# A change to a kernel

A Trainium2 kernel in raw Bass. Each change is traced through the code before it is run; then its result is given, and at the end why.

## The inputs

From the reference program:

~~~python
kernel_name = 'mk_xattn_ffn_d1_seqx_r4_ef2cb3'
~~~

The reference program's inputs, by name, type and shape:

~~~text
x: float32 [16, 256, 512]
fside_S2_0: float32 [256]
ctx_2048: float32 [16, 256, 512]
L0_xattn_k: float32 [32, 512]
L0_ffn_gate_w: float32 [64, 512]
L0_ffn_gate_up_proj: float32 [64, 512, 384]
L0_ffn_down_proj: float32 [64, 192, 512]
L0_ffn_shared_gate_w: float32 [384, 512]
L0_ffn_shared_up_w: float32 [384, 512]
L0_ffn_shared_down_w: float32 [512, 384]
~~~

## The kernel

This version passes the check below. Parts that the changes do not touch are left out, as marked.

~~~python
from contextlib import ExitStack
import numpy as np
import concourse.bass as bass
from concourse import mybir
F32 = mybir.dt.float32
F32R = mybir.dt.float32r
BF16 = mybir.dt.bfloat16
I32 = mybir.dt.int32
U32 = mybir.dt.uint32
ALU = mybir.AluOpType
ACT = mybir.ActivationFunctionType
AX = mybir.AxisListType
P = 128
B, D, L = 16, 256, 512
NH = 8
NT = D // NH
T = B * D
NC = L // P
E, K, CAP = 64, 6, 128
I = 192
SI = 2 * I
IH = I // 2
KVC = B * NH * NH
# ... lines 24 to 30 left out
NW = 4
NG = 8
NY = 4
def build(nc, x, skip, ctx_in, k, gate_w, gate_up, down, sh_gate, sh_up, sh_down,
# ... lines 35 to 37 left out
    filters = nc.dram_tensor("filters", [NT, 3, L + P], F32, kind="Internal").ap()
    with ExitStack() as stack:
        def sb(name, shape, dt=F32):
            return stack.enter_context(nc.sbuf_tensor(name, shape, dt))
        def ps(name, banks=1):
            return stack.enter_context(nc.psum_tensor(name, [P, banks * 512], F32))
        def sem(name):
            return stack.enter_context(nc.semaphore(name))
        sq = sb("sq", [P, 2, P])
        ident, same_b = sq[:, 0, :], sq[:, 1, :]
        ident16 = sb("ident16", [P, P], BF16)
        slot_c = sb("slot_c", [P, 1])
        eps = sb("eps", [P, 1])
        zeros = sb("zeros", [P, LP])
        gate_in = sb("gate_in", [E, L])
        gateT = sb("gateT", [P, NC, E])
        ring = sb("ring", [P, NW, NC * SI + 2 * L])
        stage = sb("stage", [P, NG, LP])
        xt, ct, v, x1 = (stage[:, 2 * n:2 * n + 2, 0:L] for n in range(4))
        gr = sb("gr", [P, 2, L])
# ... lines 58 to 72 stand in the diff
        kparts = [kv[0:NT, 0, part, NC - 1, 0:L + P] for part in range(2)]
        o = sb("o", [P, 2, NC, P])
        xr = sb("xr", [P, 2, L])
        xn = sb("xn", [P, 2, L])
        xT = sb("xT", [P, 2, NC, P])
        mean1, var1, sd1, rs1, nb1 = sb("mean1", [P, 1]), sb("var1", [P, 1]), sb("sd1", [P, 1]), sb("rs1", [P, 1]), sb("nb1", [P, 1])
        st2, mv2, sd2, rs2, nb2 = sb("st2", [P, 6]), sb("mv2", [P, 2]), sb("sd2", [P, 1]), sb("rs2", [P, 1]), sb("nb2", [P, 1])
        m8 = sb("m8", [P, 8])
        sc = sb("sc", [P, E + 2])
        s6 = sb("s6", [P, 8])
        marked = sb("marked", [P, E + 2])
        s8 = sb("s8", [P, 8])
        sc_all = sb("sc_all", [P, NT, E])
        mask = sb("mask", [P, NT, E], BF16)
        sums, rinv = sb("sums", [P, NT]), sb("rinv", [P, NT])
        tok = sb("tok", [P, E])
        idx_i = sb("idx_i", [P, E], I32)
        n_gu, n_d = NC * 2 * SI, SI // P * L
        sh_gu = split[:, 0:2 * n_gu].rearrange("p (a c n) -> p a c n", a=2, c=NC)
        sh_d = split[:, 2 * n_gu:2 * (n_gu + n_d)].rearrange("p (a c n) -> p a c n", a=2, c=SI // P)
        at = 2 * (n_gu + n_d)
        xTs = split[:, at:at + 4 * L].rearrange("p (s a c n) -> p s a c n", s=2, a=2, c=NC)
        hTs = split[:, at + 4 * L:at + 4 * L + 4 * SI].rearrange("p (s a c n) -> p s a c n", s=2, a=2, c=SI // P)
        c_d = split[0:IH, 0:8 * L].rearrange("p (s a c n) -> p s a c n", s=2, a=2, c=2)
        sg = vT[:].rearrange("p s c n -> p s (c n)")[:, :, 0:SI]
        hid = cT[:].rearrange("p s c n -> p s (c n)")[:, :, 0:SI]
        y = o[:].rearrange("p s c n -> p s (c n)")
        place = z[:].rearrange("p s n -> p (s n)")
        firsts, both, chosen = w[:, 1, 0:CAP], w[0:E, 1, 0:2 * CAP], w[0:E, 0, 0:CAP]
        xg = [stage[:, g, :] for g in range(NG)]
        eo = [y[:, 0, :], y[:, 1, :], w[:, 0, :], w[:, 1, :]]
        YY = [ps(f"Y{n}", 2) for n in range(2)]
        Y = [YY[n // 2][:, n % 2 * 512:(n % 2 + 1) * 512] for n in range(4)]
        TA, TB, OT, DX = ps("TA"), ps("TB"), ps("OT"), ps("DX")
        DN = [OT, DX]
        k_in, consts_in, small_in = sem("k_in"), sem("consts_in"), sem("small_in")
        gate_w_in, sh_gu_in, sh_down_in = sem("gate_w_in"), sem("sh_gu_in"), sem("sh_down_in")
        dve_setup, k_turned, k_high, k_low, filters_out, pads_out = sem("dve_setup"), sem("k_turned"), sem("k_high"), sem("k_low"), sem("filters_out"), sem("pads_out")
        dve_turn, pool_turn = sem("dve_turn"), sem("pool_turn")
        w_ps, w_sb = sem("w_ps"), sem("w_sb")
        tile_in, filter_in, g_ready = [sem("tile_in0"), sem("tile_in1")], sem("filter_in"), sem("g_ready")
# ... lines 114 to 125 stand in the diff
        max_ready, sc_ready, s8_ready = sem("max_ready"), sem("sc_ready"), sem("s8_ready")
        sc_kept, s6_ready = sem("sc_kept"), sem("s6_ready")
        sc_setup, marked_ready, mask_ready = sem("sc_setup"), sem("marked_ready"), sem("mask_ready")
        exp_ready, sums_ready, rinv_ready = sem("exp_ready"), sem("sums_ready"), sem("rinv_ready")
        prob_ready, prob_out, order_in = sem("prob_ready"), sem("prob_out"), sem("order_in")
        place_ps, place_sb, first_ready, first_cut = sem("place_ps"), sem("place_sb"), sem("first_ready"), sem("first_cut")
        half_in, chosen_ready, chosen_cut, chosen_ps = sem("half_in"), sem("chosen_ready"), sem("chosen_cut"), sem("chosen_ps")
        pad_ready, tok_ready = sem("pad_ready"), sem("tok_ready")
        b_xn_in, b_x1_in = [sem("b_xn_in0"), sem("b_xn_in1")], [sem("b_x1_in0"), sem("b_x1_in1")]
        b_xT_ps, b_xT_sb, gate_ps, up_ps = sem("b_xT_ps"), sem("b_xT_sb"), sem("gate_ps"), sem("up_ps")
        b_silu, b_hid, b_hT_ps, b_hT_sb, b_down = sem("b_silu"), sem("b_hid"), sem("b_hT_ps"), sem("b_hT_sb"), sem("b_down")
        y_ready, y_out = sem("y_ready"), [sem("y_out0"), sem("y_out1")]
        idx_ready = sem("idx_ready")
        weights_in = [sem(f"weights_in{r}") for r in range(NW)]
        gathered = [sem(f"gathered{r}") for r in range(NG)]
        c_xT_ps, c_xT_sb, c_gu, c_silu = sem("c_xT_ps"), sem("c_xT_sb"), sem("c_gu"), sem("c_silu")
        c_hid, c_hT_ps, c_hT_sb, c_down = sem("c_hid"), sem("c_hT_ps"), sem("c_hT_sb"), sem("c_down")
        c_hT_lo, c_d_high, c_d_low = sem("c_hT_lo"), sem("c_d_high"), sem("c_d_low")
        eo_ready, added = sem("eo_ready"), sem("added")
        def rows(dram, h):
            return dram.rearrange("(b h i) l -> h b i l", b=B, i=NH)[h]
        def landed(n, s, each):
            return (n - s) * (each // 2) + each
        def among(n, *numbers):
            return isinstance(n, int) and n in numbers
        x_f = x.rearrange("b d l -> (b d) l")
        c_f = ctx_in.rearrange("b d l -> (b d) l")
        skip_v = skip.rearrange("(h i) -> h i", i=NH)
        n_up = SI // P
        def weights(sp, e, r):
            sp.dma_start(ring[:, r, 0:NC * SI],
                         gate_up[e].rearrange("(p c) n -> p (c n)", p=P)).then_inc(weights_in[r], 16)
            sp.dma_start(ring[0:IH, r, NC * SI:],
                         down[e].rearrange("(p c) n -> p (c n)", p=IH)).then_inc(weights_in[r], 16)
        turn_bank = [TB, DX, TB, TB, Y[0], Y[1], TB, Y[2], Y[3], TB, Y[3]]
        n_turn = 2 * NC + n_up
        def shared_part(n):
            if n < 2 * NC:
                c, g = n // 2, n % 2
                return sh_gu[:, :, c, g * SI:(g + 1) * SI], turn_bank[n][:, 0:SI]
            return sh_d[:, :, n - 2 * NC, :], turn_bank[n][:, :]
        block = stack.enter_context(nc.Block())
        @block.sync
        def _(sp):
            def load_rows(h, s):
                sp.dma_start(xt[:, s, :], rows(x_f, h)).then_inc(tile_in[s], 16)
                sp.dma_start(ct[:, s, :], rows(c_f, h)).then_inc(tile_in[s], 16)
            def load_filter(h):
                parts, whole = filters[h, 0, 0:L], filters[h, 2, L - P:L]
                sp.dma_start(gr[:], bass.AP(parts.tensor, parts.offset, [[1, P], [L + P, 2], [1, L]])).then_inc(filter_in, 16)
# ... lines 176 to 188 stand in the diff
                sp.dma_start(filters[:, part, :], kparts[part].bitcast(F32)).then_inc(filters_out, 16)
            sp.dma_start(filters[:, 2, :], kpad).then_inc(filters_out, 16)
            load_rows(1, 1)
            sp.dma_start(slot_c[:], c_slot).then_inc(small_in, 16)
            sp.wait_ge(filters_out, 48)
            load_filter(0)
            sp.wait_ge(dve_setup, 3)
            sp.dma_start(xn_rows[T:T + CAP, :], zeros[:]).then_inc(pads_out, 16)
            sp.dma_start(out[T:T + CAP, :], zeros[:, 0:L]).then_inc(pads_out, 16)
            sp.dma_start(ring[:, 0, 0:n_up * L].rearrange("p (a l) -> p a l", a=n_up),
                         sh_gate.rearrange("(a p) l -> p a l", p=P)).then_inc(sh_gu_in, 16)
            sp.dma_start(ring[:, 1, 0:n_up * L].rearrange("p (a l) -> p a l", a=n_up),
                         sh_up.rearrange("(a p) l -> p a l", p=P)).then_inc(sh_gu_in, 16)
            sp.dma_start(ring[:, 2, 0:NC * SI].rearrange("p (a i) -> p a i", a=NC),
                         sh_down.rearrange("(a p) i -> p a i", p=P)).then_inc(sh_down_in, 16)
            def store(h, s):
                sp.wait_ge(x1_ready, h + 1)
# ... lines 206 to 215 stand in the diff
                    load_filter(h + 1)
                if not among(h, NT - 3, NT - 2, NT - 1):
# ... lines 218 to 223 stand in the diff
            iteration(2, 0)
            with sp.Fori(0, 13) as i:
                iteration(i * 2 + 3, 1)
                iteration(i * 2 + 4, 0)
            for h in range(NT - 3, NT):
                iteration(h, h % 2)
            def b_load_xn(t, s):
                if among(t, 0, 1):
                    sp.wait_ge(xT_ps, NT - 1 + t)
                    sp.wait_ge(xn_out[s], NT // 2 * 16)
                else:
                    sp.wait_ge(b_xT_ps, t - 1)
                sp.dma_start(xn[:, s, :], rows(xn_rows[0:T, 0:L], t)).then_inc(b_xn_in[s], 16)
            def b_load_x1(t, s):
                sp.wait_ge(x1_out[s], landed(t, s, 16))
                sp.dma_start(xr[:, s, :], rows(x1_rows, t)).then_inc(b_x1_in[s], 16)
            def b_store(t, s):
                sp.wait_ge(y_ready, t + 1)
                sp.dma_start(rows(out[0:T, :], t), y[:, s, :]).then_inc(y_out[s], 16)
# ... lines 243 to 257 left out
            sp.wait_ge(o_done, NC * NT)
# ... lines 259 to 262 left out
            for b in range(B):
                sp.dma_start(xn_rows[b * D:(b + 1) * D, L:].rearrange("(h j) e -> j h e", j=NH),
                             sc_all[b * NH:(b + 1) * NH, :, :]).then_inc(prob_out, 16)
# ... lines 266 to 283 left out
                    sp.wait_ge(c_down, i * NW + r + 1)
                    weights(sp, i * NW + r + NW, r)
        @block.tensor
        def _(pe):
            pe.wait_ge(consts_in, 16)
            pe.wait_ge(gate_w_in, 16)
            for c in range(NC):
                last = pe.transpose(Y[0][:, c * E:(c + 1) * E], gate_in[:, c::NC], ident[0:E, 0:E])
            last.then_inc(w_ps, 1)
            def transposes(h, s):
                pe.wait_ge(v_ready, h + 1)
                for c in range(NC):
                    last = pe.transpose(TA[:, c * P:(c + 1) * P], v[:, s, c * P:(c + 1) * P], ident)
                last.then_inc(vT_ps, 1)
# ... lines 298 to 306 stand in the diff
                    if c == 0:
                        pe.wait_ge(g_ready, h + 1)
                    if c < NC - 1:
                        pe.wait_ge(kv_ready, h * (NC - 1) + c + 1)
                    else:
                        pe.wait_ge(kvp_ready, h * NC + NC)
                    if not (among(h, 0) and c < 2):
                        pe.wait_ge(z_done, u - 1)
                n = slice(half * 512, (half + 1) * 512)
                y = YY[c % 2][:, n]
                for a in range(min(c, NC - 2) + 1):
                    high, low = (toep[:, s, part, (c - a) * P:(c - a + 1) * P] for part in range(2))
                    pe.matmul(y, high, kv[:, s, 0, a, n], start=(a == 0), stop=False)
                    pe.matmul(y, high, kv[:, s, 1, a, n], start=False, stop=False)
                    last = pe.matmul(y, low, kv[:, s, 0, a, n], start=False, stop=(a == c))
                if c == NC - 1:
                    last = pe.matmul(y, toep0[:, s, :], kv3[s][:, n], start=False, stop=True)
# ... lines 324 to 330 stand in the diff
            def turn_xn(h, s):
                pe.wait_ge(xn_ready, h + 1)
                for c in range(NC):
                    last = pe.transpose(TA[:, c * P:(c + 1) * P], xn[:, s, c * P:(c + 1) * P], ident)
                last.then_inc(xT_ps, 1)
            def router(h, s):
                pe.wait_ge(xT_sb, h + 1)
                for c in range(NC):
                    last = pe.matmul(DX[:, 0:E], xT[:, s, c, :], gateT[:, c, :], start=(c == 0), stop=(c == NC - 1))
                last.then_inc(logit_ps, 1)
            def turn_weights(n):
                if n == 0:
# ... lines 343 to 349 stand in the diff
                    pe.wait_ge(z_done, NC * NT)
                else:
                    before = max(m for m in range(n) if turn_bank[m] is turn_bank[n])
                    pe.wait_ge(sh_lo, before + 1)
                if n < 2 * NC:
                    c, g = n // 2, n % 2
                    pe.wait_ge(sh_gu_in, 32)
                    for a in range(n_up):
                        last = pe.transpose(turn_bank[n][:, a * P:(a + 1) * P],
                                            ring[:, g, a * L + c:(a + 1) * L:NC], ident)
                else:
                    a = n - 2 * NC
                    pe.wait_ge(sh_down_in, 16)
                    for c in range(NC):
                        last = pe.transpose(turn_bank[n][:, c * P:(c + 1) * P],
                                            ring[:, 2, c * SI + a * P:c * SI + (a + 1) * P], ident)
                last.then_inc(w_ps, 1)
            def iteration(h, s):
                conv(h, s, 0, 0)
                conv(h, s, 0, 1)
                if not among(h, NT - 1):
                    pe.wait_ge(vT_sb, h + 1)
# ... lines 372 to 378 stand in the diff
                conv(h, s, 1, 0)
                conv(h, s, 1, 1)
                if not among(h, 0):
                    turn_o(h - 1, 1 - s)
                if among(h, NT - 1):
                    turn_weights(1)
                conv(h, s, 2, 0)
                conv(h, s, 2, 1)
                if among(h, NT - 1):
                    turn_weights(2)
                conv(h, s, 3, 0)
                if not among(h, 0):
                    if not among(h, NT - 1):
                        pe.wait_ge(vT_sb, h + 2)
                    turn_xn(h - 1, 1 - s)
                if among(h, NT - 1):
# ... lines 395 to 403 stand in the diff
            pe.wait_ge(w_sb, 1)
            for h in range(3):
                iteration(h, h % 2)
            with pe.Fori(0, 13) as i:
                iteration(i * 2 + 3, 1)
                iteration(i * 2 + 4, 0)
            for h in range(NT - 3, NT):
                iteration(h, h % 2)
            def places(g):
                if g == 0:
                    pe.wait_ge(mask_ready, NT)
                    pe.wait_ge(dve_setup, 4)
                    pe.wait_ge(x1_ready, NT)
                    pe.wait_ge(sc_ready, NT)
# ... lines 418 to 424 left out
            def turn_chosen():
                pe.wait_ge(chosen_ready, NF)
                pe.wait_ge(b_hT_lo, LIST_AT - 1)
                pe.transpose(TB[:, SI:SI + E], chosen, ident[0:E, 0:E]).then_inc(chosen_ps, 1)
            def b_turn(t, s):
                pe.wait_ge(b_xn_in[s], landed(t, s, 16))
# ... lines 431 to 433 left out
            def b_half(t, s, g):
                for c in range(NC):
                    for a, b in ((0, 0), (0, 1), (1, 0)):
                        last = pe.matmul(Y[2 * s + g][:, 0:SI], xTs[:, s, a, c, :], sh_gu[:, b, c, g * SI:(g + 1) * SI],
# ... lines 438 to 482 left out
            pe.wait_ge(sc_ready, NT - 1)
# ... lines 484 to 513 left out
            def c_up(e, s, r, part):
                for c in range(2 * part, 2 * part + 2):
                    last = pe.matmul(Y[s][:, 0:SI], xT[:, s, c, :], ring[:, r, c * SI:(c + 1) * SI],
# ... lines 517 to 557 left out
                c_iteration(e, e % NG, last=(e == E - 1))
            c_turn_hid(E - 1, 1)
            pe.wait_ge(eo_ready, E - 2)
            c_out(E - 1, 1)
        @block.scalar
        def _(act):
            act.wait_ge(k_in, 16)
            act.activation(kpad[:, 0:L], z[0:NT, 0, ::-1], ACT.Copy).then_inc(k_turned, 1)
            act.wait_ge(k_turned, 1)
            act.wait_ge(dve_setup, 1)
            act.activation(kparts[0], kpad, ACT.Copy).then_inc(k_high, 1)
            def minus_mean1(h, s):
                act.wait_ge(tile_in[s], landed(h, s, 32))
                if not among(h, 0):
# ... lines 572 to 578 stand in the diff
                act.activation(v[:, s, :], xt[:, s, :], ACT.Square, bias=mean1[:, 0:1], accum_out=var1[:]).then_inc(ln1_var, 1)
            def sqrt1(h):
                act.wait_ge(ln1_var, h + 1)
                if not among(h, 0):
                    act.wait_ge(ln1_rstd, h)
                act.activation(sd1[:], var1[:], ACT.Sqrt, bias=eps[:, 0:1], scale=1.0 / L).then_inc(ln1_sd, 1)
            def apply1(h, s):
                act.wait_ge(ln1_nb, h + 1)
                act.activation(v[:, s, :], xt[:, s, :], ACT.Identity, bias=nb1[:, 0:1], scale=rs1[:, 0:1]).then_inc(v_ready, 1)
            def filter_blocks(h, s):
                act.wait_ge(filter_in, h * 32 + 32)
                if not among(h, 0, 1):
# ... lines 591 to 601 stand in the diff
                    act.wait_ge(kvp_ready, (h - 1) * NC)
                act.activation(vT[:, s, :, :].rearrange("p c n -> p (c n)"), TA[:, :], ACT.Copy).then_inc(vT_sb, 1)
                act.wait_ge(cT_ps, h + 1)
                if not among(h, 0, 1):
                    act.wait_ge(z_done, (h - 1) * NC)
                act.activation(cT[:, s, :, :].rearrange("p c n -> p (c n)"), TB[:, :], ACT.Copy).then_inc(cT_sb, 1)
            def kv_high_part(h, s, c):
                act.wait_ge(kvp_ready, h * NC + c + 1)
                if not among(h, 0, 1) and c == 0:
                    act.wait_ge(conv_done, (h - 1) * NC)
                act.activation(kv[:, s, 0, c, :], kvp[c], ACT.Copy).then_inc(kv_high, 1)
            def sqrt2(h):
                act.wait_ge(ln2_mv, h + 1)
                act.activation(sd2[:], mv2[:, 1:2], ACT.Sqrt, bias=eps[:, 0:1]).then_inc(ln2_sd, 1)
            def apply2(h, s):
                act.wait_ge(ln2_nb, h + 1)
                if not among(h, 0, 1):
                    act.wait_ge(xn_out[s], landed(h - 2, s, 16))
                act.activation(xn[:, s, :].rearrange("p (c q) -> p c q", c=NC), x1[:, s, :].rearrange("p (q c) -> p c q", c=NC),
                               ACT.Identity, bias=nb2[:, 0:1], scale=rs2[:, 0:1]).then_inc(xn_ready, 1)
            def evacuate_xn(h, s):
# ... lines 623 to 625 left out
                act.activation(xT[:, s, :, :].rearrange("p c n -> p (c n)"), TA[:, :], ACT.Copy).then_inc(xT_sb, 1)
            def keep_scores(h):
                act.wait_ge(sc_ready, h + 1)
                act.activation(sc_all[:, bass.ds(h, 1), :].rearrange("p a e -> p (a e)"), sc[:, 0:E], ACT.Copy).then_inc(sc_kept, 1)
            def experts_mask(h):
                act.wait_ge(marked_ready, h + 1)
                mk = mask[:, bass.ds(h, 1), :].rearrange("p a e -> p (a e)")
                act.activation(mk, marked[:, 0:E], ACT.Relu, scale=1.0 / MARK).then_inc(mask_ready, 1)
            def shared_high(n):
                part, bank = shared_part(n)
                act.wait_ge(w_ps, n + 2)
                if n == 0:
                    act.wait_ge(conv_done, NC * (NT - 1))
                if n == 2 * NC:
                    act.wait_ge(conv_done, NC * NT)
                act.activation(part[:, 0, :], bank, ACT.Copy).then_inc(w_sb, 1)
# ... lines 642 to 648 stand in the diff
                if nxt:
                    evacuate(h + 1, 1 - s)
                else:
                    shared_high(0)
                    shared_high(1)
                if nxt2:
                    minus_mean1(h + 2, s)
                if nxt:
                    kv_high_part(h + 1, 1 - s, 0)
                if nxt2:
                    squares1(h + 2, s)
                if nxt:
                    kv_high_part(h + 1, 1 - s, 1)
                if nxt2:
# ... lines 663 to 670 left out
                if nxt:
# ... lines 672 to 682 left out
            act.activation(gateT[:].rearrange("p c e -> p (c e)"), Y[0][:, 0:NC * E], ACT.Copy).then_inc(w_sb, 1)
# ... lines 684 to 690 left out
            def b_evacuate(t, s):
# ... lines 692 to 694 left out
                act.activation(xTs[:, s, 0, :, :].rearrange("p c n -> p (c n)"), TA[:, :], ACT.Copy).then_inc(b_xT_sb, 1)
            def b_gate(t, s):
# ... lines 697 to 699 left out
                act.activation(sg[:, s, :], Y[2 * s][:, 0:SI], ACT.Silu).then_inc(b_silu, 1)
            def b_evacuate_hid(t, s):
# ... lines 702 to 704 left out
                act.activation(hTs[:, s, 0, :, :].rearrange("p c n -> p (c n)"), TB[:, 0:SI], ACT.Copy).then_inc(b_hT_sb, 1)
# ... lines 706 to 742 left out
            def c_evacuate(e, s, first=False):
# ... lines 744 to 748 left out
                act.activation(xT[:, s, :, :].rearrange("p c n -> p (c n)"), TA[:, :], ACT.Copy).then_inc(c_xT_sb, 1)
# ... lines 750 to 756 left out
            def c_evacuate_hid(e, s):
# ... lines 758 to 762 left out
                act.activation(hTs[0:IH, s, 0, 0:2, :].rearrange("p c n -> p (c n)"), TB[0:IH, 0:2 * P], ACT.Copy).then_inc(c_hT_sb, 1)
            def c_down_high(e, r):
# ... lines 765 to 768 left out
                act.activation(c_d[:, s, 0, :, :].rearrange("p c n -> p (c n)"), ring[0:IH, r, NC * SI:], ACT.Copy).then_inc(c_d_high, 1)
# ... lines 770 to 777 left out
            c_evacuate(0, 0, first=True)
            for e in range(NW):
                c_iteration(e, e)
            with act.Fori(1, E // NW - 1) as i:
                for r in range(NW):
                    c_iteration(i * NW + r, r)
            for e in range(E - NW, E):
                c_iteration(e, e % NW, last=(e == E - 1))
            c_evacuate_hid(E - 1, 1)
        @block.gpsimd
        def _(pool):
            def product(h, s, c):
                if c == 0:
                    pool.wait_ge(vT_sb, h + 1)
# ... lines 792 to 799 stand in the diff
                to = kvp[c] if c < NC - 1 else kv3[s]
                pool.tensor_tensor(to.rearrange("p (b j i) -> p b j i", i=NH, j=NH), a, d,
                                   ALU.mult).then_inc(kvp_ready, 1)
            def low_part(h, s, c):
                pool.wait_ge(kvp_ready, h * NC + c + 1)
                pool.wait_ge(kv_high, h * (NC - 1) + c + 1)
                if not among(h, 0, 1) and c == 0:
# ... lines 807 to 817 stand in the diff
                low_part(h, s, 0)
# ... lines 819 to 828 stand in the diff
                tile(i * 2 + 3, 1)
                tile(i * 2 + 4, 0)
            tile(NT - 1, 1)
            pool.wait_ge(pads_out, 32)
            def fetch(e):
                r = e % NG
                if e >= NG:
                    pool.wait_ge(eo_ready, e - NG + 1)
                pool.sem_inc(pool_turn, 1)
                pool.indirect_dma_start(out=xg[r], out_offset=None, in_=xn_rows,
                                        in_offset=bass.IndirectOffsetOnAxis(ap=idx_i[:, e:e + 1], axis=0),
                                        ).then_inc(gathered[r], 16)
            def add(e):
                pool.wait_ge(eo_ready, e + 1)
# ... lines 843 to 845 left out
                pool.indirect_dma_start(out=out, out_offset=bass.IndirectOffsetOnAxis(ap=idx_i[:, e:e + 1], axis=0),
                                        in_=eo[e % NY], in_offset=None, compute_op=ALU.add).then_inc(added, 16)
            for s in range(2):
                pool.wait_ge(xn_out[s], NT // 2 * 16)
            pool.wait_ge(prob_out, B * 16)
# ... lines 851 to 855 left out
            for e in range(E):
                if e + NG - 1 < E:
                    fetch(e + NG - 1)
                add(e)
            pool.wait_ge(added, E * 16)
        @block.vector
        def _(dve):
# ... lines 863 to 869 left out
            dve.memset(s6[:, K:], OTHER).then_inc(sc_setup, 1)
            dve.wait_ge(consts_in, 16)
            dve.tensor_copy(ident16[:], ident).then_inc(dve_setup, 1)
            def rstd1(h):
                dve.wait_ge(ln1_sd, h + 1)
                if not among(h, 0):
                    dve.wait_ge(v_ready, h)
                dve.reciprocal(rs1[:], sd1[:]).then_inc(ln1_rstd, 1)
            def shift1(h):
                dve.wait_ge(ln1_rstd, h + 1)
                dve.tensor_scalar(nb1[:], mean1[:, 0:1], rs1[:, 0:1], None, ALU.mult).then_inc(ln1_nb, 1)
            def stats2(h, s):
                dve.wait_ge(x1_ready, h + 1)
# ... lines 883 to 888 left out
                dve.bn_aggr(mv2[:], st2[:]).then_inc(ln2_mv, 1)
            def rstd2(h):
                dve.wait_ge(ln2_sd, h + 1)
                dve.reciprocal(rs2[:], sd2[:]).then_inc(ln2_rstd, 1)
            def shift2(h):
                dve.wait_ge(ln2_rstd, h + 1)
                dve.tensor_scalar(nb2[:], mv2[:, 0:1], rs2[:, 0:1], -1.0, ALU.mult, ALU.mult).then_inc(ln2_nb, 1)
            def times(h, s, c):
                dve.wait_ge(conv_done, h * NC + c + 1)
                if not (among(h, 0) and c < 2):
                    dve.wait_ge(o_done, h * NC + c - 1)
                m = cT[:, s, c, :].rearrange("p (b i) -> p b i", i=NH).unsqueeze(2).to_broadcast([P, B, NH, NH])
                dve.tensor_tensor(zz[c % 2].rearrange("p (b j i) -> p b j i", j=NH, i=NH),
                                  YY[c % 2][:, :].rearrange("p (b j i) -> p b j i", j=NH, i=NH), m, ALU.mult).then_inc(z_done, 1)
# ... lines 903 to 919 stand in the diff
            def best_logit(h):
                dve.wait_ge(logit_ps, h + 1)
                dve.sem_inc(dve_turn, 1)
                dve.max(m8[:], DX[:, 0:E]).then_inc(max_ready, 1)
            def scores(h):
                dve.wait_ge(max_ready, h + 1)
                if not among(h, 0):
                    dve.wait_ge(sc_kept, h)
                dve.tensor_scalar(sc[:, 0:E], DX[:, 0:E], m8[:, 0:1], FLOOR, ALU.subtract, ALU.max).then_inc(sc_ready, 1)
            def best_scores(h):
                dve.wait_ge(sc_ready, h + 1)
                dve.sem_inc(dve_turn, 1)
# ... lines 932 to 938 stand in the diff
                    dve.wait_ge(mask_ready, h)
                dve.sem_inc(dve_turn, 1)
                dve.match_replace(marked[:], s6[:], sc[:], MARK).then_inc(marked_ready, 1)
            def shared_low(n):
                part, bank = shared_part(n)
                dve.wait_ge(w_sb, n + 2)
                dve.tensor_tensor(part[:, 1, :], bank, part[:, 0, :].bitcast(F32), ALU.subtract).then_inc(sh_lo, 1)
            def iteration(h, s):
                prev, prev2 = not among(h, 0), not among(h, 0, 1)
                nxt, nxt2 = not among(h, NT - 1), not among(h, NT - 2, NT - 1)
                if prev:
                    times(h - 1, 1 - s, 3)
                if prev2:
                    best_logit(h - 2)
# ... lines 953 to 973 stand in the diff
                    stats2(h - 1, 1 - s)
                if not nxt:
                    shared_low(1)
                if prev:
                    mean2(h - 1)
                total(h, s, 1)
                if prev:
                    rstd2(h - 1)
                if nxt2:
                    rstd1(h + 2)
                if prev:
# ... lines 985 to 991 stand in the diff
                if not nxt:
                    shared_low(3)
# ... lines 994 to 1002 stand in the diff
                iteration(h, h % 2)
            with dve.Fori(0, 13) as i:
                iteration(i * 2 + 3, 1)
                iteration(i * 2 + 4, 0)
            for h in range(NT - 3, NT):
                iteration(h, h % 2)
            def order_places(g):
                dve.wait_ge(place_ps, g + 1)
                if g == 0:
                    dve.wait_ge(order_in, 16)
                dve.tensor_tensor(place[:, g * 512:(g + 1) * 512], place[:, g * 512:(g + 1) * 512], DN[g % 2][:, :],
                                  ALU.mult).then_inc(place_sb, 1)
            def first_best(n):
                if n == 0:
# ... lines 1017 to 1037 left out
            def tokens():
                dve.wait_ge(chosen_ps, 1)
                dve.tensor_scalar(tok[:], TB[:, SI:SI + E], 0.0, slot_c[:, 0:1], ALU.is_equal, ALU.mult).then_inc(pad_ready, 1)
                dve.wait_ge(pad_ready, 1)
                dve.tensor_tensor(tok[:], tok[:], TB[:, SI:SI + E], ALU.subtract).then_inc(tok_ready, 1)
                dve.wait_ge(tok_ready, 1)
                dve.tensor_scalar(idx_i[:], tok[:], float(T), None, ALU.add).then_inc(idx_ready, 1)
# ... lines 1045 to 1048 left out
            def b_hidden_low(t, s):
                dve.wait_ge(b_hT_sb, t + 1)
                dve.tensor_tensor(hTs[:, s, 1, :, :].rearrange("p c n -> p (c n)"), TB[:, 0:SI],
                                  hTs[:, s, 0, :, :].rearrange("p c n -> p (c n)").bitcast(F32), ALU.subtract).then_inc(b_hT_lo, 1)
            def b_hidden(t, s):
                dve.wait_ge(b_silu, t + 1)
                dve.wait_ge(up_ps, t + 1)
                if not among(t, 0, 1):
                    dve.wait_ge(b_hT_ps, t - 1)
                dve.tensor_tensor(hid[:, s, :], Y[2 * s + 1][:, 0:SI], sg[:, s, :], ALU.mult).then_inc(b_hid, 1)
            def b_result(t, s):
                dve.wait_ge(b_down, t + 1)
                dve.wait_ge(b_x1_in[s], landed(t, s, 16))
                if not among(t, 0, 1):
                    dve.wait_ge(y_out[s], landed(t - 2, s, 16))
                dve.tensor_tensor(y[:, s, :], DN[s][:, :], xr[:, s, :], ALU.add).then_inc(y_ready, 1)
# ... lines 1065 to 1070 stand in the diff
            b_rows_low(0, 0)
            shared_low(7)
            add_x1(NT - 1, 1)
            best_scores(NT - 2)
            stats2(NT - 1, 1)
            mean2(NT - 1)
            rstd2(NT - 1)
            six_scores(NT - 2)
            shift2(NT - 1)
            experts_marked(NT - 2)
            shared_low(8)
            best_logit(NT - 1)
            scores(NT - 1)
            best_scores(NT - 1)
            six_scores(NT - 1)
# ... lines 1086 to 1089 left out
            dve.tensor_reduce(sums[:], sc_all[:], AX.X, ALU.add).then_inc(sums_ready, 1)
# ... lines 1091 to 1096 left out
            dve.tensor_tensor(sc_all[:], sc_all[:], rinv[:].unsqueeze(2).to_broadcast([P, NT, E]),
                              ALU.mult).then_inc(prob_ready, 1)
# ... lines 1099 to 1130 left out
            def c_hidden(e, s):
# ... lines 1132 to 1136 left out
                dve.tensor_tensor(hid[:, s, 0:I], Y[s][:, I:2 * I], sg[:, s, 0:I], ALU.mult).then_inc(c_hid, 1)
            def c_result(e, g):
# ... lines 1139 to 1144 left out
                dve.tensor_scalar(eo[r], DN[s][:, :], xg[g][:, bass.ds(e + L, 1)], None, ALU.mult).then_inc(eo_ready, 1)
# ... lines 1146 to 1149 left out
            def c_down_low(e, r):
                s = r % 2
                dve.wait_ge(c_d_high, e + 1)
                dve.tensor_tensor(c_d[:, s, 1, :, :].rearrange("p c n -> p (c n)"), ring[0:IH, r, NC * SI:],
# ... lines 1154 to 1170 left out
def constants():
    p = np.arange(P)
    b, j = p // NH, p % NH
    sq = np.stack([np.eye(P), b[:, None] == b[None]], 1).astype(np.float32)
    tile = np.arange(NT).reshape(1, NT // 2, 2).transpose(2, 0, 1)[:, :, :, None]
    order = T - ((b * D + j)[None, None, None, :] + NH * tile)
    order = np.broadcast_to(order.reshape(2, 1, T // 2), (2, E, T // 2)).astype(np.float32)
    return {"sq": sq, "order": order.reshape(P, T // 2), "slot": np.arange(P, dtype=np.float32).reshape(P, 1)}
def kernel(**inputs):
# ... lines 1180 to 1193 left out
    return r.results[0]["out_0_dram"][:T].reshape(B, D, L)
~~~

## The check

Each version is built for the chip and then run in the instruction-level simulator with its race detector on. The run must end, and the outputs must be finite and agree with the reference within bounds. A version can fail by a data race, a semaphore race, a deadlock, NaN or inf, wrong values, a read of memory that it has not written, or a refusal by the build. The simulator fills memory that was never written with NaN and refuses most reads of bytes that still belong to an earlier tile.

## Change 1, to the kernel above

~~~diff
--- before.py
+++ after.py
@@ -58,15 +58,16 @@
         gr0 = sb("gr0", [P, P])
         toep = sb("toep", [P, 2, 2, L], F32R)
         toep0 = sb("toep0", [P, 2, P])
-        skip_c = sb("skip_c", [P, 2, 1])
+        skip_c = sb("skip_c", [P, 2, NH])
         w = sb("w", [P, 2, L])
-        skip_b = sb("skip_b", [P, 2, P])
+        vct = sb("vct", [P, NC * B])
         vT = sb("vT", [P, 2, NC, P])
         cT = sb("cT", [P, 2, NC, P])
         split = sb("split", [P, 2 * 2 * NC * KVC], F32R)
         kv = split[:].rearrange("p (s a c n) -> p s a c n", s=2, a=2, c=NC)
-        kvp = [ring[:, 3, 0:KVC], ring[:, 3, KVC:2 * KVC], ring[:, 0, SI * NC:]]
-        kv3 = [ring[:, 1, SI * NC:], ring[:, 2, SI * NC:]]
+        kvp_all = ring[:, 0:NC - 1, SI * NC:]
+        kvp = [kvp_all[:, n, :] for n in range(NC - 1)]
+        kv3 = [ring[:, 3, 0:KVC], ring[:, 3, KVC:2 * KVC]]
         z = sb("z", [P, 4, 512])
         zz = [z[:, 2 * n:2 * n + 2, :].rearrange("p s n -> p (s n)") for n in range(2)]
         kin, kpad = z[0:NT, 0, :], zz[1][0:NT, 0:L + P]
@@ -114,12 +115,12 @@
         skip_in = [sem("skip_in0"), sem("skip_in1")]
         ln1_mean, ln1_var, ln1_sd, ln1_rstd = sem("ln1_mean"), sem("ln1_var"), sem("ln1_sd"), sem("ln1_rstd")
         ln1_nb, ln2_nb, kvp_ready, kv_high = sem("ln1_nb"), sem("ln2_nb"), sem("kvp_ready"), sem("kv_high")
-        skip_ready = sem("skip_ready")
+        diag_ready, vct_ready, skip_ready, o_whole = sem("diag_ready"), sem("vct_ready"), sem("skip_ready"), sem("o_whole")
         b_xT_lo, b_hT_lo, sh_lo = sem("b_xT_lo"), sem("b_hT_lo"), sem("sh_lo")
-        v_ready, w_ready = sem("v_ready"), sem("w_ready")
-        vT_ps, cT_ps, dx_ps, vT_sb, cT_sb = sem("vT_ps"), sem("cT_ps"), sem("dx_ps"), sem("vT_sb"), sem("cT_sb")
+        v_ready = sem("v_ready")
+        vT_ps, cT_ps, vT_sb, cT_sb = sem("vT_ps"), sem("cT_ps"), sem("vT_sb"), sem("cT_sb")
         kv_ready, conv_done, z_done, o_done = sem("kv_ready"), sem("conv_done"), sem("z_done"), sem("o_done")
-        dc_ready, xr_ready, oT_ps, x1_ready = sem("dc_ready"), sem("xr_ready"), sem("oT_ps"), sem("x1_ready")
+        xr_in, oT_ps, x1_ready = [sem("xr_in0"), sem("xr_in1")], sem("oT_ps"), sem("x1_ready")
         ln2_stats, ln2_mv, ln2_sd, ln2_rstd = sem("ln2_stats"), sem("ln2_mv"), sem("ln2_sd"), sem("ln2_rstd")
         xn_ready, xT_ps, xT_sb, logit_ps = sem("xn_ready"), sem("xT_ps"), sem("xT_sb"), sem("logit_ps")
         x1_out, xn_out = [sem("x1_out0"), sem("x1_out1")], [sem("xn_out0"), sem("xn_out1")]
@@ -176,13 +177,11 @@
                 sp.dma_start(gr0[:], bass.AP(whole.tensor, whole.offset, [[1, P], [1, P]])).then_inc(filter_in, 16)
             def load_skip(h, s):
                 row = skip_v[h]
-                sp.dma_start(skip_c[:, s, :], bass.AP(row.tensor, row.offset, [[0, B], [1, NH], [1, 1]])).then_inc(skip_in[s], 16)
+                sp.dma_start(skip_c[:, s, :], bass.AP(row.tensor, row.offset, [[0, P], [1, NH]])).then_inc(skip_in[s], 16)
             sp.dma_start(kin, k).then_inc(k_in, 16)
             load_rows(0, 0)
             sp.dma_start(sq[:], c_sq).then_inc(consts_in, 16)
             sp.dma_start(gate_in[:], gate_w).then_inc(gate_w_in, 16)
-            load_skip(0, 0)
-            load_skip(1, 1)
             sp.wait_ge(k_high, 1)
             sp.wait_ge(k_low, 1)
             for part in range(2):
@@ -206,10 +205,14 @@
                 sp.dma_start(rows(x1_rows, h), x1[:, s, :]).then_inc(x1_out[s], 16)
                 sp.wait_ge(xn_ready, h + 1)
                 sp.dma_start(rows(xn_rows[0:T, 0:L], h), xn[:, s, :]).then_inc(xn_out[s], 16)
+            def load_residual(h, s):
+                if not among(h, 0, 1):
+                    sp.wait_ge(x1_ready, h - 1)
+                load_skip(h, s)
+                sp.dma_start(xr[:, s, :], rows(x_f, h)).then_inc(xr_in[s], 16)
             def load_tile(h, s):
-                sp.wait_ge(xr_ready, h - 1)
+                sp.wait_ge(cT_ps, h - 1)
                 load_rows(h, s)
-                load_skip(h, s)
             def iteration(h, s):
                 if not among(h, NT - 1):
                     sp.wait_ge(g_ready, h + 1)
@@ -218,6 +221,9 @@
                     load_tile(h + 3, 1 - s)
                 if not among(h, 0):
                     store(h - 1, 1 - s)
+                if not among(h, NT - 1):
+                    load_residual(h + 1, 1 - s)
+            load_residual(0, 0)
             load_tile(2, 0)
             iteration(0, 0)
             iteration(1, 1)
@@ -298,9 +304,6 @@
                 for c in range(NC):
                     last = pe.transpose(TB[:, c * P:(c + 1) * P], ct[:, s, c * P:(c + 1) * P], ident)
                 last.then_inc(cT_ps, 1)
-                pe.wait_ge(w_ready, h + 1)
-                pe.wait_ge(skip_ready, h + 1)
-                pe.matmul(DX[:, :], skip_b[:, s, :], w[:, s, :], start=True, stop=True).then_inc(dx_ps, 1)
             def conv(h, s, c, half):
                 u = h * NC + c
                 if half == 0:
@@ -324,7 +327,7 @@
                 if half == 1:
                     last.then_inc(conv_done, 1)
             def turn_o(h, s):
-                pe.wait_ge(o_done, h * NC + NC)
+                pe.wait_ge(o_whole, h + 1)
                 for c in range(NC):
                     last = pe.transpose(OT[:, c * P:(c + 1) * P], o[:, s, c, :], ident)
                 last.then_inc(oT_ps, 1)
@@ -343,7 +346,6 @@
                     pe.wait_ge(cT_sb, NT)
                 elif n == 1:
                     pe.wait_ge(sc_ready, NT - 2)
-                    pe.wait_ge(xr_ready, NT)
                 elif n in (4, 5):
                     pe.wait_ge(z_done, NC * NT - 1)
                 elif n in (7, 8):
@@ -372,7 +374,6 @@
                     pe.wait_ge(cT_sb, h + 1)
                     if not among(h, 0, 1):
                         pe.wait_ge(xT_sb, h - 1)
-                        pe.wait_ge(sc_ready, h - 1)
                     transposes(h + 1, 1 - s)
                 else:
                     turn_weights(0)
@@ -395,9 +396,9 @@
                     turn_weights(3)
                 conv(h, s, 3, 1)
                 if not among(h, 0):
-                    if not among(h, NT - 1):
-                        pe.wait_ge(xr_ready, h + 2)
-                    else:
+                    if not among(h, 1):
+                        pe.wait_ge(sc_ready, h - 1)
+                    if among(h, NT - 1):
                         pe.wait_ge(sh_lo, 2)
                     router(h - 1, 1 - s)
             transposes(0, 0)
@@ -572,7 +573,6 @@
                     act.wait_ge(ln1_nb, h)
                 if not among(h, 0, 1):
                     act.wait_ge(vT_ps, h - 1)
-                    act.wait_ge(w_ready, h - 1)
                 act.activation(v[:, s, :], xt[:, s, :], ACT.Copy, scale=-1.0 / L, accum_out=mean1[:]).then_inc(ln1_mean, 1)
             def squares1(h, s):
                 act.wait_ge(ln1_mean, h + 1)
@@ -591,11 +591,6 @@
                     act.wait_ge(conv_done, (h - 1) * NC)
                 act.activation(toep0[:, s, :], gr0[:, ::-1], ACT.Copy)
                 act.activation(toep[:, s, :, :], gr[:, :, ::-1], ACT.Copy).then_inc(g_ready, 1)
-            def skip_block(h, s):
-                act.wait_ge(skip_in[s], landed(h, s, 16))
-                if not among(h, 0, 1):
-                    act.wait_ge(dx_ps, h - 1)
-                act.activation(skip_b[:, s, :], same_b, ACT.Copy, scale=skip_c[:, s, :]).then_inc(skip_ready, 1)
             def evacuate(h, s):
                 act.wait_ge(vT_ps, h + 1)
                 if not among(h, 0, 1):
@@ -642,7 +637,6 @@
             def iteration(h, s):
                 prev, nxt, nxt2 = not among(h, -1, 0), not among(h, NT - 1), not among(h, NT - 2, NT - 1)
                 if nxt:
-                    skip_block(h + 1, 1 - s)
                     filter_blocks(h + 1, 1 - s)
                 if not among(h, -1, 0, 1):
                     keep_scores(h - 2)
@@ -792,8 +786,10 @@
                     pool.wait_ge(cT_sb, h + 1)
                 if c < NC - 1:
                     if not among(h, 0):
+                        pool.wait_ge(diag_ready, h * 2 - 1)
                         pool.wait_ge(kv_ready, (h - 1) * (NC - 1) + c + 1)
                 elif not among(h, 0, 1):
+                    pool.wait_ge(diag_ready, h * 2 - 2)
                     pool.wait_ge(conv_done, (h - 1) * NC)
                 a = vT[:, s, c, :].rearrange("p (b i) -> p b i", i=NH).unsqueeze(2).to_broadcast([P, B, NH, NH])
                 d = cT[:, s, c, :].rearrange("p (b j) -> p b j", j=NH).unsqueeze(3).to_broadcast([P, B, NH, NH])
@@ -807,11 +803,6 @@
                     pool.wait_ge(conv_done, (h - 1) * NC)
                 pool.tensor_tensor(kv[:, s, 1, c, :], kvp[c], kv[:, s, 0, c, :].bitcast(F32),
                                    ALU.subtract).then_inc(kv_ready, 1)
-            def v_ctx(h, s):
-                pool.wait_ge(v_ready, h + 1)
-                if not among(h, 0, 1):
-                    pool.wait_ge(dx_ps, h - 1)
-                pool.tensor_tensor(w[:, s, :], v[:, s, :], ct[:, s, :], ALU.mult).then_inc(w_ready, 1)
             def tile(h, s):
                 product(h, s, 0)
                 product(h, s, 1)
@@ -819,10 +810,7 @@
                 product(h, s, 2)
                 low_part(h, s, 1)
                 product(h, s, 3)
-                if not among(h, NT - 1):
-                    v_ctx(h + 1, 1 - s)
                 low_part(h, s, 2)
-            v_ctx(0, 0)
             for h in range(3):
                 tile(h, h % 2)
             with pool.Fori(0, 14) as i:
@@ -903,17 +891,36 @@
             def total(h, s, c):
                 dve.wait_ge(z_done, h * NC + c + 1)
                 dve.tensor_reduce(o[:, s, c, :], zz[c % 2].rearrange("p (n i) -> p n i", i=NH), AX.X, ALU.add).then_inc(o_done, 1)
+            def diagonals(h, s, last):
+                dve.wait_ge(kvp_ready, h * NC + (NC if last else NC - 1))
+                if not last:
+                    dve.wait_ge(skip_in[s], landed(h, s, 16))
+                    if not among(h, 0, 1):
+                        dve.wait_ge(o_whole, h - 1)
+                n, c = (1, NC - 1) if last else (NC - 1, 0)
+                products = kv3[s].unsqueeze(1) if last else kvp_all
+                products = products.rearrange("p c (b n) -> p c b n", b=B)[:, :, :, 0:NH * NH:NH + 1]
+                skips = skip_c[:, s, :].unsqueeze(1).unsqueeze(1).to_broadcast([P, n, B, NH])
+                dve.tensor_tensor(w[:, s, c * P:(c + n) * P].rearrange("p (c b i) -> p c b i", c=n, i=NH),
+                                  products, skips, ALU.mult).then_inc(diag_ready, 1)
+            def v_ctx(h, s):
+                dve.wait_ge(diag_ready, h * 2 + 2)
+                if not among(h, 0):
+                    dve.wait_ge(skip_ready, h)
+                dve.tensor_reduce(vct[:], w[:, s, :].rearrange("p (n i) -> p n i", i=NH), AX.X, ALU.add).then_inc(vct_ready, 1)
             def skip_term(h, s):
-                dve.wait_ge(dx_ps, h + 1)
-                dve.tensor_tensor(DX[:, :], DX[:, :], ct[:, s, :], ALU.mult).then_inc(dc_ready, 1)
-            def residual(h, s):
-                dve.wait_ge(dc_ready, h + 1)
-                if not among(h, 0, 1):
-                    dve.wait_ge(x1_ready, h - 1)
-                dve.tensor_tensor(xr[:, s, :], DX[:, :], xt[:, s, :], ALU.add).then_inc(xr_ready, 1)
+                dve.wait_ge(vct_ready, h + 1)
+                dve.tensor_tensor(w[:, s, :].rearrange("p (n i) -> p n i", i=NH),
+                                  cT[:, s, :, :].rearrange("p c (b i) -> p (c b) i", i=NH),
+                                  vct[:].unsqueeze(2).to_broadcast([P, NC * B, NH]), ALU.mult).then_inc(skip_ready, 1)
+            def add_skip(h, s):
+                dve.wait_ge(o_done, h * NC + NC)
+                dve.wait_ge(skip_ready, h + 1)
+                whole = o[:, s, :, :].rearrange("p c n -> p (c n)")
+                dve.tensor_tensor(whole, whole, w[:, s, :], ALU.add).then_inc(o_whole, 1)
             def add_x1(h, s):
                 dve.wait_ge(oT_ps, h + 1)
-                dve.wait_ge(xr_ready, h + 1)
+                dve.wait_ge(xr_in[s], landed(h, s, 16))
                 if not among(h, 0, 1):
                     dve.wait_ge(x1_out[s], landed(h - 2, s, 16))
                 dve.tensor_tensor(x1[:, s, :], OT[:, :], xr[:, s, :], ALU.add).then_inc(x1_ready, 1)
@@ -932,7 +939,7 @@
                 dve.max(s8[:], sc[:, 0:E]).then_inc(s8_ready, 1)
             def six_scores(h):
                 dve.wait_ge(s8_ready, h + 1)
-                dve.tensor_copy(s6[:, 0:K], s8[:, 0:K]).then_inc(s6_ready, 1)
+                dve.tensor_scalar(s6[:, 0:K], s8[:, 0:K], 1.0, None, ALU.mult).then_inc(s6_ready, 1)
             def experts_marked(h):
                 dve.wait_ge(s6_ready, h + 1)
                 if not among(h, 0):
@@ -953,21 +960,20 @@
                     scores(h - 2)
                 if prev:
                     total(h - 1, 1 - s, 3)
+                    add_skip(h - 1, 1 - s)
                 times(h, s, 0)
                 if prev2:
                     best_scores(h - 2)
-                if nxt:
-                    skip_term(h + 1, 1 - s)
-                else:
+                diagonals(h, s, False)
+                if not nxt:
                     shared_low(0)
                 total(h, s, 0)
                 times(h, s, 1)
+                diagonals(h, s, True)
                 if prev2:
                     six_scores(h - 2)
                 if prev:
                     add_x1(h - 1, 1 - s)
-                if nxt:
-                    residual(h + 1, 1 - s)
                 if prev2:
                     experts_marked(h - 2)
                 if prev:
@@ -985,7 +991,9 @@
                     shift2(h - 1)
                 if nxt2:
                     shift1(h + 2)
+                v_ctx(h, s)
                 times(h, s, 2)
+                skip_term(h, s)
                 if not nxt:
                     shared_low(2)
                 total(h, s, 2)
@@ -994,9 +1002,6 @@
             for h in range(2):
                 rstd1(h)
                 shift1(h)
-                if h == 0:
-                    skip_term(0, 0)
-                    residual(0, 0)
             dve.wait_ge(small_in, 16)
             dve.wait_ge(sc_setup, 2)
             for h in range(3):
@@ -1065,6 +1070,7 @@
             times(NT - 1, 1, 3)
             best_logit(NT - 2)
             total(NT - 1, 1, 3)
+            add_skip(NT - 1, 1)
             scores(NT - 2)
             for n in range(4, 7):
                 shared_low(n)
~~~

### Trace

1. The hunks in order.
- Buffers: `skip_c` grows to [P,2,8]; `skip_b` goes; `vct` [P,64] is added. `kvp` moves to the tails of ring slots 0-2, and `kv3` to ring slot 3, columns 0:2048.
- Semaphores: `w_ready`, `dx_ps`, `dc_ready` and `xr_ready` go; `diag_ready`, `vct_ready`, `o_whole` and `xr_in[2]` come. `skip_ready` changes producer.
- SP: the skip load is broadcast to all partitions. `load_residual` loads `skip_c` and `xr`. `load_tile` waits on `cT_ps`.
- PE: the DX skip matmul goes, `turn_o` waits on `o_whole`, and the `sc_ready` wait moves in front of `router`.
- ACT: `skip_block` and the `w_ready` wait go.
- Pool: `v_ctx` goes, and `product` gains `diag_ready` waits.
- DVE: `diagonals`, `v_ctx`, `skip_term` and `add_skip` are added, `residual` goes, and `six_scores` becomes a multiply by 1.0.

2. Shapes and ring geometry. KVC = 16*64 = 1024, and a ring row has 4*384+1024 = 2560 columns. `ring[:, 0:3, 1536:]` is [128,3,1024]. The shared weights fill columns 0:1536 of slots 0, 1 and 2, so they miss the tails. Slot 3 holds `kv3` at 0:1024 and 1024:2048, with no shared weight in it. Space shrinks per partition: -1024 for `skip_b`, +256 for `vct`, +56 for `skip_c`.

3. Are the new operands legal? `0:64:9` yields 0,9,...,63, eight elements. The operand is [128,3,16,8], three free dims, the same number as `times` uses. The skip broadcast is [128,n,16,8]. `w[:, s, c*P:(c+n)*P]` is 384 wide for the first call and 128 for the last, at column 384. In `skip_term`, `(c b)` merges since 128 = 16*8. All are SBUF F32 starting at partition 0, so the quadrant hang described in the Trainium skill's VectorE page does not arise.

4. Is the mathematics the same? Formerly DX[b,j] = sum_i skip_i v_i c_i, then times `ct`[b,j], plus `xt`. `product` makes (b,j,i) = vT[b,i]*cT[b,j], so index b*64+9i is v_i c_i. `diagonals` multiplies by skip_i, `v_ctx` sums eight, and `skip_term` multiplies by cT[c,(b j)]. `o[:, s, c, n]` has n = (b j) and the same chunk and position as `cT`: `times` pairs the chunks, and `product` puts cT[b,j] at (b,j,i). Adding before the transpose gives the old sum, and `xr` now supplies plain x in the (b i) row order. It matches.

5. `w` and `vct` lifetimes. `v_ctx` waits for `diag_ready` 2h+2, so both pieces are written (h=0: 2; h=31: 64). `skip_term` overwrites `w[s]` after `vct_ready` h+1, so the reduction has read it. `v_ctx` waits `skip_ready` h before rewriting `vct`. `diagonals(h)` waits `o_whole` h-1, which is `add_skip(h-2)`, the last reader of that slot. For h=2 that is 1. The same-engine read-after-write cases all have semaphores, as the VectorE page requires. Closed.

6. Can Pool overwrite products too early? `product(h,0..2)` waits `diag_ready` 2h-1: after `diagonals(h-1,False)` the count is 2(h-1)+1 = 2h-1. The `kv_ready` wait covers the low-part reader, which itself waited for `kv_high`. `product(h,3)` waits 2h-2, which is `diagonals(h-2,True)`, and `conv_done` (h-1)*NC covers PE. For h=1, slot 1 of `kv3` is fresh.

7. `skip_c` and `xr` on SP. `landed(h,s,16)`: h=0 and 1 give 16, h=2 gives 32, h=31 gives 256 = 16 loads of 16. `load_residual(h)` waits `x1_ready` h-1, that is `add_x1(h-2)`. That instruction follows DVE's waits on `xr_in` and `skip_in` for h-2, and follows `v_ctx(h-3)`. Is `diagonals(h-2,True)` finished by then? `add_x1(h-2)` runs in iteration h-1, after `v_ctx(h-2)` in iteration h-2 has waited for `diag_ready`. So there is one DMA in flight per semaphore and no overwrite under a read.

8. `load_tile(h)` waits `cT_ps` h-1: the PE has finished `ct` of h-2. Readers of `xt` are `minus_mean1`, `squares1` and `apply1`, and `transposes` waits for `v_ready` h-1 first. Old DVE and Pool reads of `xt`, `ct` and `v` are gone, so dropping `w_ready` in `minus_mean1` leaves `vT_ps` h-1 covering the remaining reader of `v`. The earlier `tile_in[s]` wait precedes too.

9. cT reuse. `evacuate(h)` waits `z_done` (h-1)*NC, made by `times(h-2,3)`. Does `skip_term(h-2)` still read `cT[s]`? It is issued before that `times` on DVE, and the VectorE page says the next op does not start until the pipe drains, so its read has ended. Closed.

10. `o`: `total(h,s,0)` overwrites the slot after `turn_o(h-2)`; DVE waited `oT_ps` h-1 in `add_x1(h-2)`. `turn_o` waits `o_whole` h+1, and `add_skip` waits all four `o_done` counts.

11. DX. Its writers are now `router` and the shared-weight/place banks. `router(h-1)` waits `sc_ready` h-1, meaning `scores(h-2)` has read DX. For h=1 nothing was there. For h=31, `turn_weights(1)` waits `sc_ready` 30, and the router then waits `sh_lo` 2. The bank is never shared by two engines at once.

12. Deadlock, first trips. SP issues `load_residual(0,0)`, then `load_tile(2,0)` (`cT_ps` 1, from `transposes(0,0)`). DVE iteration 0: `times(0,0)`; `diagonals(0,False)` needs `kvp_ready` 3, reached after `low_part(0,0)`; `diagonals(0,True)` needs 4, after `low_part(0,1)`, which needs `kv_high` 2 from ACT's iteration -1. None needs later DVE work. SP iteration 0 waits `cT_ps` 2, which PE reaches after conv 0 of tile 0.

13. Middle trip h. `diagonals(h,True)` stands before `add_x1(h-1)`. It needs `kv_high` 3h+2, in ACT iteration h-1, whose preceding waits include those on `tile_in` of h+1 (SP iteration h-2), `ln1_nb` h+1 (DVE iteration h-2) and `product(h,0)` (`diag_ready` 2h-1, DVE iteration h-1). `skip_in` for h comes from SP iteration h-1, behind `store(h-2)`, whose `x1_ready` h-1 is DVE iteration h-1. `turn_o(h-1)` needs `add_skip(h-1)`, at the head of DVE iteration h. No cycle. The last trip is alike: `add_skip(31)` precedes `add_x1(31)`.

14. The tail. Expert weights overwrite ring slot 3, where `kv3[1]` is read by `conv(31,3)`. The first weight loads are in left-out SP lines. The printed `sp.wait_ge(o_done, NC * NT)` would cover PE and DVE reads for anything after it; a load placed before it cannot be judged. `w` is reused as `firsts`, `both` and `chosen`, after `places` waits `x1_ready` NT, which follows `add_skip(31)`. `xr` is reloaded by `b_load_x1`, whose earlier reader remains `add_x1`.

15. `six_scores`: an fp32 multiply by 1.0 is exact, so `match_replace` still finds equal values.

16. Weighing. No fault is found in the printed lines. The riskiest new access is `diagonals` reading products that Pool rewrites, closed by `pool.wait_ge(diag_ready, h * 2 - 1)` and `h * 2 - 2`. The remaining doubt is the unseen first load into ring slot 3. The forecast is that the version passes.

Verdict before the run: it passes the check (chance of passing: 85 in 100).

### Result

The version passed the check. It also gave the right result on a Trainium2 chip.

## Why change 1 passed

A near version failed with a data race:

~~~text
RaceCondition: Single-core race (core 0)
READ(skip_c) without proper synchronization with prior op WRITE(skip_c) that updates skip_in0 to 32, but this READ only waited on skip_in0 >= 16. The prior op is SDMA packets on HWDGE queue of SP (qSPDynamicHW) engines 0,1,2,3,4,5,6,7,8,9,10,11,12,13,14,15 (#22 on engine 0).
Prior Instruction I-79 :  SP DMACopy out=[dt.float32@skip_c_set:[[16, 128], [1, 8]]] in=[dt.float32@in_fside_S2_0_dram_set+16:[[0, 128], [1, 8]]] queue=qSPDynamicHW mode=Copy oob_is_err=True cce_op=AluOpType.bypass single_packet=False ant_dge_precooked=True  update:S[skip_in0]+=16
[cut]
~~~

From that version to this one:

~~~diff
--- before.py
+++ after.py
@@ -183,6 +183,4 @@
             sp.dma_start(sq[:], c_sq).then_inc(consts_in, 16)
             sp.dma_start(gate_in[:], gate_w).then_inc(gate_w_in, 16)
-            load_skip(0, 0)
-            load_skip(1, 1)
             sp.wait_ge(k_high, 1)
             sp.wait_ge(k_low, 1)
@@ -211,9 +209,9 @@
                 if not among(h, 0, 1):
                     sp.wait_ge(x1_ready, h - 1)
+                load_skip(h, s)
                 sp.dma_start(xr[:, s, :], rows(x_f, h)).then_inc(xr_in[s], 16)
             def load_tile(h, s):
                 sp.wait_ge(cT_ps, h - 1)
                 load_rows(h, s)
-                load_skip(h, s)
             def iteration(h, s):
                 if not among(h, NT - 1):
@@ -226,6 +224,6 @@
                 if not among(h, NT - 1):
                     load_residual(h + 1, 1 - s)
+            load_residual(0, 0)
             load_tile(2, 0)
-            load_residual(0, 0)
             iteration(0, 0)
             iteration(1, 1)
~~~

`skip_c` has two slots, so tile h's skip values replace tile h-2's. Every DVE read of a slot must therefore finish before the new DMA starts. `load_residual` ensures this: `sp.wait_ge(x1_ready, h - 1)` precedes `load_skip(h, s)`. That count comes from `add_x1(h-2)`, in DVE iteration h-1. `v_ctx(h-2)` already stood in iteration h-2, waiting for `diag_ready` 2(h-2)+2, so both `diagonals` reads had completed.

The near version issued `load_skip(h, s)` in `load_tile`, behind `cT_ps` h-1 only. That count shows PE has transposed tile h-2's `ct`; it says nothing about DVE reading `skip_c`. For h=2 the gate is `cT_ps` 1. The message fits: I-79 reads the source at +16, which is row 2 of 8 values, and raises `skip_in0` to 32, while the read waited only for 16. That wait is `landed(0, 0, 16)`, so the reader is likely one of tile 0's `diagonals`. The message does not name it.

The differing lines remove the two early loads, move `load_skip` behind the `x1_ready` wait, and put `load_residual(0, 0)` first, so tile 0's values are still loaded.

The deciding rule comes from the code's two-slot reuse and from the message: a slot that DVE reads may be refilled by a DMA only after its last DVE reader is known to be done.

The trace in hindsight. The forecast was right. Step 7 decided it, deriving the `x1_ready` gate and the earlier `diag_ready` wait; its 16, 32 and 256 recount correctly. Step 16 ranked the Pool product reads as riskiest, not this one.

Step 1 is false in listing `skip_term` as added: the diff keeps `def skip_term(h, s):` and replaces its body.

Step 9 is false in "the next op does not start until the pipe drains": the VectorE page adds that an op not held starts earlier. The PSUM page's strict FIFO queue for VectorE is the better support.

Step 11 is false in "Its writers are now `router` and the shared-weight/place banks": `DN = [OT, DX]` is also what `b_result` and `c_result` read as down products.

Step 14 rested on left-out lines. The pass settles, for the simulator, the first load into ring slot 3.

To carry over. When a double-buffered load moves or its readers change engine, check that the wait before the refill is reached only after the slot's last reader has finished, not merely after another engine has finished with a neighbouring buffer.
